# A change to a kernel

A Trainium2 kernel in raw Bass for eight cores. Each change is traced through the code before it is run; then its result is given, and at the end why.

## The inputs

From the reference program:

~~~python
kernel_name = 'mk_seq_postln_d1_jaxref_1024_2b0b7f'
~~~

The reference program's inputs, by name, type and shape, before any split over the cores:

~~~text
L0_attn_x: float32 [4, 4096, 1024]
L0_attn_W_in: float32 [1024, 3072]
L0_attn_b_in: float32 [3072]
L0_attn_k0: float32 [1, 1024, 128]
L0_attn_k1: float32 [1, 1024, 128]
L0_attn_gamma: float32 [1024]
L0_attn_beta: float32 [1024]
L0_attn_W_out: float32 [1024, 1024]
L0_attn_b_out: float32 [1024]
L0_ffn_norm1_w: float32 [1024]
L0_ffn_w1: float32 [4096, 1024]
L0_ffn_act_scale: float32 [1]
L0_ffn_act_bias: float32 [1]
L0_ffn_norm2_w: float32 [4096]
L0_ffn_w2: float32 [1024, 4096]
~~~

## The kernel

This version passes the check below.

~~~python
import numpy as np
import ml_dtypes
import concourse.bass as bass
import concourse.mybir as mybir
from concourse.bass_utils import run_bass_kernel_spmd
F32 = mybir.dt.float32
BF16 = mybir.dt.bfloat16
F16 = mybir.dt.float16
F8 = mybir.dt.float8e4
OP = mybir.AluOpType
ACT = mybir.ActivationFunctionType
AX = mybir.AxisListType.X
BFnp = ml_dtypes.bfloat16
D = 1024
OPROJ = 3072
HID = 4096
KS = 128
TILE = 128
NHALO = 2
NT = 16
NALL = NHALO + NT
NWELEM = float(HID * D)
_TRIG_NAMES = ("wf1a", "wf1b", "wf2a", "wf2b", "winv1", "nwinv1", "winv2",
               "mc", "mi", "mb")
def _phase_pair(phase_int, sgn):
    P = np.mod(phase_int, 256).astype(np.int64)
    S = np.asarray(sgn, np.float64).copy()
    quarter = (P % 64 == 0)
    v0 = np.select([P == 0, P == 64, P == 128, P == 192], [0.0, 1.0, 0.0, -1.0])
    S = np.where(quarter, S * v0, S)
    P = np.where(quarter, 64, P)
    return P.astype(np.float32), S.astype(np.float32)
def _host_consts():
    N = 256
    t = np.arange(N)[:, None]
    f = np.arange(128)[None, :]
    c = {}
    def put(name, phase, sgn):
        P, S = _phase_pair(phase, np.broadcast_to(np.asarray(sgn, np.float64),
                                                  P0.shape))
        c["P_" + name] = P
        c["SGN_" + name] = S
    P0 = np.zeros((128, 128))
    put("wf1a", t[:128] * f + 64, 1.0)
    put("wf1b", t[128:] * f + 64, 1.0)
    ph = t * f
    ph[:, 0:1] = 128 * t + 64
    sg = np.full((N, 128), -1.0)
    sg[:, 0] = 1.0
    put("wf2a", ph[:128], sg[:128])
    put("wf2b", ph[128:], sg[128:])
    fr = np.arange(128)[:, None]
    j = np.arange(128, 256)[None, :]
    ph1 = fr * j + 64
    sg1 = np.where(fr == 0, 1.0 / N, 2.0 / N) * np.ones_like(j, dtype=np.float64)
    put("winv1", ph1, sg1)
    put("nwinv1", ph1, -sg1)
    ph2 = fr * j
    ph2[0:1, :] = 128 * j + 64
    sg2 = np.full((128, 128), -2.0 / N)
    sg2[0, :] = 1.0 / N
    put("winv2", ph2, sg2)
    kk = np.arange(KS)[:, None]
    put("mc", kk * f + 64, 1.0)
    phi = kk * f
    sgi = np.full((KS, 128), -1.0)
    sgi[:, 0] = 0.0
    put("mi", phi, sgi)
    phb = kk * f + 64
    phb[:, 0:1] = 128 * kk + 64
    put("mb", phb, 1.0)
    c["trig_p"] = np.concatenate([c.pop("P_" + n) for n in _TRIG_NAMES], axis=1).astype(BFnp)
    c["trig_s"] = np.concatenate([c.pop("SGN_" + n) for n in _TRIG_NAMES], axis=1).astype(BFnp)
    c["ones_sq"] = np.ones((128, 128), np.float32)
    return c
NKEEP = 3
_CONST_SPECS = (("trig_p", [128, 1280], BF16), ("trig_s", [128, 1280], BF16),
                ("ones_sq", [128, 128], F32))
_ENGS = ("tensor", "vector", "scalar", "gpsimd", "sync")
_DMA_LANES = {"DS": 12, "DQ": 16}
_SEMS = (("T", "V", "S", "Q")
         + tuple(f"DS{i}" for i in range(_DMA_LANES["DS"]))
         + tuple(f"DQ{i}" for i in range(_DMA_LANES["DQ"])))
_INC = {"tensor": "T", "vector": "V", "scalar": "S", "gpsimd": "Q"}
class Sch:
    def __init__(self):
        self.ops = {e: [] for e in _ENGS}
        self.cnt = {s: 0 for s in _SEMS}
        self.lane = {"DS": 0, "DQ": 0}
    @staticmethod
    def _flat(toks):
        out = []
        def rec(d):
            if not d:
                return
            if isinstance(d, tuple) and len(d) == 2 and isinstance(d[0], str):
                out.append(d)
                return
            for x in d:
                rec(x)
        rec(tuple(toks))
        return tuple(out)
    def op(self, eng, fn, after=(), inc=True):
        sem = _INC[eng] if inc else None
        if sem:
            self.cnt[sem] += 1
        self.ops[eng].append((fn, self._flat(after), sem, 1))
        return (sem, self.cnt[sem]) if sem else None
    def dma(self, eng, out, in_, after=(), **kw):
        q = "DQ" if eng == "gpsimd" else "DS"
        sem = f"{q}{self.lane[q]}"
        self.lane[q] = (self.lane[q] + 1) % _DMA_LANES[q]
        after = self._flat(after)
        if self.cnt[sem] > 0:
            after = after + ((sem, self.cnt[sem]),)
        self.cnt[sem] += 16
        self.ops[eng].append((lambda e: e.dma_start(out=out, in_=in_, **kw), after, sem, 16))
        return (sem, self.cnt[sem])
    def everything(self):
        return tuple((s, v) for s, v in self.cnt.items() if v > 0)
    def replay(self, eng_name, e, sems):
        waited = {}
        for fn, after, sem, by in self.ops[eng_name]:
            need = {}
            for s, v in after:
                if waited.get(s, 0) < v:
                    waited[s] = v
                    need[s] = v
            need = list(need.items())
            for s, v in need[:-1]:
                e.wait_ge(sems[s], v)
            inst = fn(e)
            if need:
                inst.wait_op(sems[need[-1][0]], need[-1][1], "sem-ge")
            if sem:
                inst.then_inc(sems[sem], by)
class Arena:
    def __init__(self, nc):
        self.nc = nc
        self.base = (nc.sbuf_base + 31) // 32 * 32
        self.total = nc.sbuf_top - self.base
        self.cur = 0
    def alloc(self, name, shape, dtype):
        per_part = int(np.prod(shape[1:])) * mybir.dt.size(dtype)
        off = (self.cur + 31) // 32 * 32
        self.cur = off + per_part
        assert self.cur <= self.total, \
            f"SBUF arena overflow at {name}: {self.cur} > {self.total}"
        return self.nc.alloc_sbuf_tensor_at(name, shape, dtype,
                                            offset=self.base + off)
def build_nc():
    nc = bass.Bass("TRN2", target_bir_lowering=False)
    dram = {}
    def din(name, shape, dtype=F32):
        dram[name] = nc.dram_tensor(name, shape, dtype, kind="ExternalInput").ap()
        return dram[name]
    x_own = din("x_own", [NT * TILE, D])
    x_halo = din("x_halo", [NHALO * TILE, D])
    hm = din("hm", [128, NHALO])
    W_in = din("W_in", [D, OPROJ])
    b_in = din("b_in", [1, OPROJ])
    kT_d = [din("k0_t", [KS, D]), din("k1_t", [KS, D])]
    gamma_t = din("gamma_t", [128, 8])
    beta_t = din("beta_t", [128, 8])
    W_out = din("W_out", [D, D])
    b_out = din("b_out", [1, D])
    nw1_r = din("nw1_r", [1, D])
    w1_t = din("w1_t", [D, HID])
    as_i = din("as_i", [1, 1])
    ab_i = din("ab_i", [1, 1])
    nw2_r = din("nw2_r", [1, HID])
    w2_t = din("w2_t", [HID, D])
    for cn, cs, cdt in _CONST_SPECS:
        din("c_" + cn, cs, cdt)
    out_d = nc.dram_tensor("out", [NT * TILE, D], F32, kind="ExternalOutput").ap()
    sc_xp = nc.dram_tensor("sc_xp", [NT * TILE, D], BF16, kind="Internal").ap()
    ar = Arena(nc)
    A = ar.alloc
    ones_sq = A("ones_sq", [128, 128], F32)
    trig = A("trig", [128, 7 * 128], BF16)
    hm_s = A("hm_s", [128, NHALO], F32)
    cc = A("cc", [128, 4], F32)
    asab = A("asab", [128, 2], F32)
    wsum = [A(f"wsum{i}", [128, 32], F32) for i in range(2)]
    wq = [A(f"wq{i}", [128, 4], F32) for i in range(2)]
    ln = {p: A("ln" + p, [128, 5 * NALL], F32) for p in "12"}
    xp_t = [A("xp0", [128, D], BF16)]
    stat = A("stat", [128, 8 * NT], F32)
    ch = A("ch", [128, 8 * 2 * NT], F32)
    mv3 = A("mv3", [128, 5 * NT], F32)
    bnst = A("bnst", [128, 24], F32)
    ss2 = A("ss2", [128, 4 * NT], F32)
    am2 = A("am2", [128, 4 * NT], F32)
    stg = [A(f"stg{i}", [128, 1024], F32) for i in range(2)]
    o_wq1 = ar.cur
    wq1 = A("wq1", [128, 8 * HID], F8)
    o_wq2 = ar.cur
    wq2a = A("wq2a", [128, 16 * D], F8)
    o_free = ar.cur
    Wg = [A(f"Wg{g}", [128, 8 * D], BF16) for g in range(3)]
    o_Wo = ar.cur
    Wo = A("Wo", [128, 8 * D], BF16)
    o_K = ar.cur
    Ktab = [[A(f"K{k}{n}", [128, D], BF16) for n in "CIB"] for k in range(2)]
    o_beff = ar.cur
    beff = [A(f"beff{g}", [128, D], BF16) for g in range(3)]
    bo = A("bo", [128, D], BF16)
    o_xr = ar.cur
    xr = [A(f"xr{i}", [128, D], F32) for i in range(6)]
    o_xn = ar.cur
    xn = A("xn", [128, D], BF16)
    sink = A("sink", [128, D], BF16)
    xnT = [A(f"xnT{i}", [128, D], BF16) for i in range(3)]
    o_v = ar.cur
    v_b = [A(f"v{i}", [128, D], BF16) for i in range(2)]
    x1_b = A("x1b", [128, D], BF16)
    o_x2 = ar.cur
    x2_b = A("x2b", [128, D], BF16)
    o_y1 = ar.cur
    y1 = [A(f"y1_{i}", [128, D], BF16) for i in range(2)]
    y2 = A("y2", [128, D], BF16)
    y2T = A("y2T", [128, D], BF16)
    Pb = [A(f"Pb{i}", [128, D], BF16) for i in range(4)]
    xpo = A("xpo", [128, D], BF16)
    ar.cur = o_wq1
    wst = [A(f"wst{i}", [128, D], F32) for i in range(8)]
    ar.cur = o_wq2
    stg += [A(f"stg{i}", [128, 1024], F32) for i in range(2, 6)]
    ar.cur = o_Wo
    wst += [A(f"wst{i}", [128, D], F32) for i in range(8, 12)]
    wst += stg[2:]
    ar.cur = o_y1
    acc = [A(f"acc{i}", [128, D], F32) for i in range(2)] + [stg[0]]
    ar.cur = o_free + 8 * D * 2
    tg = [A(f"tg{i}", [128, 1280], BF16) for i in range(2)]
    tg += [A(f"tg{i}", [128, 1280], F32) for i in range(2, 5)]
    ar.cur = o_x2
    trigk = A("trigk", [128, 3 * 128], F32)
    gamma_s = A("gamma_s", [128, 8], F32)
    beta_s = A("beta_s", [128, 8], F32)
    assert ar.cur <= o_x2 + D * 2
    ar.cur = o_free
    wq2b = A("wq2b", [128, 16 * D], F8)
    ar.cur = o_free + 8 * D
    t1 = [A("t1_0", [128, D], F32)]
    sqj = [A("sqj0", [128, D], BF16)]
    q16 = [A("q16_0", [128, D], F16)]
    assert ar.cur == o_free + 8 * D * 2
    t1.append(A("t1_1", [128, D], F32))
    sqj.append(A("sqj1", [128, D], BF16))
    q16 += [A(f"q16_{i}", [128, D], F16) for i in (1, 2)]
    xp_t += [A(f"xp{i}", [128, D], BF16) for i in (1, 2)]
    xq2o = [A("xq2o0", [128, D], BF16)]
    assert ar.cur == o_free + 16 * D * 2
    nw2r = A("nw2r", [128, HID], BF16)
    xq2o.append(A("xq2o1", [128, D], BF16))
    xq1T1 = A("xq1T1", [128, D], BF16)
    assert ar.cur <= o_free + 24 * D * 2
    ar.cur = o_K
    t2f = {2: A("t2f2", [128, D], F32)}
    ar.cur = o_K + 3 * D * 2
    t2f[3] = A("t2f3", [128, D], F32)
    ar.cur = o_beff
    t2f[0], t2f[1] = (A(f"t2f{i}", [128, D], F32) for i in range(2))
    ar.cur = o_xr
    stg += [A(f"stg{i}", [128, 1024], F32) for i in (6, 7)]
    r1s = [A(f"r1s{i}", [128, D], F32) for i in range(2)]
    ar.cur = o_xn
    xq1 = A("xq1", [128, D], BF16)
    nw1r = A("nw1r", [128, D], BF16)
    xq1T = [A("xq1T0", [128, D], BF16), xq1T1]
    ar.cur = o_v
    xq2T = [A(f"xq2T{i}", [128, D], BF16) for i in range(4)]
    assert ar.cur == o_y1
    out_t = A("outb", [128, D], F32)
    sch = Sch()
    op, dma = sch.op, sch.dma
    from contextlib import ExitStack
    ctx = ExitStack()
    ps = [ctx.enter_context(nc.psum_tensor(f"ps{i}", [128, 1024], F32)) for i in range(4)]
    sems = {s: ctx.enter_context(nc.semaphore("sem_" + s)) for s in _SEMS}
    free = {}
    F = free.get
    turn = [3, 0, 1, 2]
    def rot():
        i = turn.pop(0)
        turn.append(i)
        return i, F(f"ps{i}")
    def half(i, h):
        return ps[i][:, h * 512:(h + 1) * 512]
    def act(out, in_, func, after=(), **kw):
        return op("scalar", lambda e: e.activation(out, in_, func, **kw), after)
    def tt(out, a, b, o, after=()):
        return op("vector", lambda e: e.tensor_tensor(out, a, b, o), after)
    def ts(out, a, s1, s2, o0, o1=None, after=()):
        if o1 is None:
            return op("vector", lambda e: e.tensor_scalar(out, a, s1, None, o0), after)
        return op("vector", lambda e: e.tensor_scalar(out, a, s1, s2, o0, o1), after)
    def stt(out, a, s, b, o0, o1, after=()):
        return op("vector", lambda e: e.scalar_tensor_tensor(out, a, s, b, o0, o1), after)
    def table(sid, after=()):
        op("scalar", lambda e: e.add_instruction(mybir.InstLoadActFuncSet(
            name=nc.get_next_instruction_name(), act_func_set_id=sid, ins=[], outs=[])),
           after, inc=False)
    from concourse.hw_specs import get_activation_tables
    sin_set = log_set = None
    for _i, _funcs in enumerate(get_activation_tables(nc.m.arch).values()):
        fs = set(_funcs)
        if sin_set is None and ACT.Sin in fs:
            sin_set = _i
        if log_set is None and {ACT.Identity, ACT.Square, ACT.Relu, ACT.Abs, ACT.Sign,
                                ACT.Ln, ACT.Exp}.issubset(fs):
            log_set = _i
    MAGIC = 12582912.0
    tok_c = None
    for i, val in enumerate((1e-5, 1e-8, -MAGIC)):
        tok_c = op("vector", (lambda i, val: lambda e: e.memset(cc[:, i:i + 1], val))(i, val))
    eps5, eps8, nmagic = (cc[:, i:i + 1] for i in range(3))
    def xsrc(j):
        return x_halo[j * TILE:(j + 1) * TILE, :] if j < NHALO else \
            x_own[(j - NHALO) * TILE:(j - NHALO + 1) * TILE, :]
    tok_x, tok_ln1, tok_xn, tok_xnT, tok_xadd = {}, {}, {}, {}, {}
    tok_v, tok_x1, tok_x2, tok_y1, tok_y2, tok_y2T = {}, {}, {}, {}, {}, {}
    tok_r, tok_ln2, tok_st, out_ps = {}, {}, {}, {}
    def xload(j):
        tok_x[j] = dma("sync", xr[j % 6][:], xsrc(j), (F(f"xr{j % 6}"),))
    tok_tp = dma("sync", tg[0][:], dram["c_trig_p"])
    tok_bt = dma("sync", beta_s[:], beta_t)
    tok_gm = dma("sync", gamma_s[:], gamma_t)
    tok_bin = [None] * 3
    def bias_row(g):
        z = op("vector", lambda e: e.memset(acc[g][:], 0.0), (F("stg0") if g == 2 else None,))
        tok_bin[g] = dma("sync", acc[g][0:1, :], b_in[:, g * D:(g + 1) * D], (z,))
    bias_row(0)
    bias_row(1)
    tok_ts = dma("sync", tg[1][:], dram["c_trig_s"])
    xload(0)
    xload(1)
    tok_kT = [dma("sync", stg[k_][:], kT_d[k_]) for k_ in range(2)]
    tok_ones = dma("sync", ones_sq[:], dram["c_ones_sq"])
    tok_hm = dma("sync", hm_s[:], hm)
    tok_wst = [None] * 24
    def wst_load(p, after=()):
        g, c = divmod(p, 8)
        tok_wst[p] = dma("gpsimd", wst[p % 16][:],
                         W_in[c * 128:(c + 1) * 128, g * D:(g + 1) * D], after)
    for p in range(16):
        wst_load(p)
    _tp = 2.0 * np.pi
    _chi = float(np.float32(_tp / 256.0))
    _clo = float(np.float32(_tp / 256.0 - np.float64(_chi)))
    _thi = float(np.float32(_tp))
    _tlo = float(np.float32(_tp - np.float64(_thi)))
    tok_trig = {}
    def trig_sin():
        tP, tA, tB, tC = (tg[i][:] for i in (0, 2, 3, 4))
        k = ts(tA, tP, _chi, None, OP.mult, after=(tok_tp,))
        k = stt(tB, tP, _clo, tA, OP.mult, OP.add, (k,))
        k = ts(tA, tP, 128.5, None, OP.is_gt, after=(k,))
        k = stt(tC, tA, -_thi, tB, OP.mult, OP.add, (k,))
        k = stt(tB, tA, -_tlo, tC, OP.mult, OP.add, (k,))
        tok_trig["s"] = act(tC, tB, ACT.Sin, (k,))
        table(log_set)
    def trig_signs():
        k = tok_trig["s"]
        tok_trig["k"] = tt(trigk[:], tg[4][:, 896:1280], tg[1][:, 896:1280], OP.mult, (k, tok_ts))
        tok_trig["f"] = tt(trig[:], tg[4][:, 0:896], tg[1][:, 0:896], OP.mult)
        free["tg"] = tok_trig["f"]
    wf = {n: trig[:, i * 128:(i + 1) * 128] for i, n in enumerate(_TRIG_NAMES[:7])}
    km = [trigk[:, i * 128:(i + 1) * 128] for i in range(3)]
    def rsqrt(tmp, dst, src, n, eps, after):
        a = act(tmp, src, ACT.Ln, (after, tok_c), scale=1.0 / n, bias=eps)
        return act(dst, tmp, ACT.Exp, (a,), scale=-0.5)
    def ln_parts(pre, j, buf, dst, junk, after, dst_free=()):
        nmu, sq, lv, rs, nmr = (ln[pre][:, 5 * j + i:5 * j + i + 1] for i in range(5))
        a = act(junk[:], buf[:], ACT.Identity, after, scale=-1.0 / D, accum_out=nmu)
        if junk is sink:
            free["sink"] = a
        yield
        b = act(junk[:], buf[:], ACT.Square, (a, F("sink") if junk is sink else None), bias=nmu, accum_out=sq)
        if junk is sink:
            free["sink"] = b
        yield
        b = rsqrt(lv, rs, sq, D, eps5, b)
        b = act(nmr, nmu, ACT.Identity, (b,), scale=rs)
        yield act(dst[:], buf[:], ACT.Identity, (b, dst_free), scale=rs, bias=nmr)
    def ln1(j, between=(0, 0)):
        x, T = xr[j % 6], xnT[j % 3]
        n, name = (xpo, "xpo") if j in (1, 3) else (xn, "xn")
        parts = ln_parts("1", j, x, n, sink, (tok_x[j], F("sink")), F(name))
        for k in between:
            next(parts)
            work(k)
        tok_xn[j] = next(parts)
        if j < NHALO:
            free[f"xr{j % 6}"] = tok_xn[j]
        tok_xnT[j] = dma("sync", T[:].rearrange("p (j r) -> p j r", j=8), n[:],
                         (tok_xn[j], F(f"xnT{j % 3}")), transpose=True)
        free[name] = tok_xnT[j]
    tok_wg = [(), (), ()]
    tok_beff = [None] * 3
    tok_cast, tok_acc = [None] * 24, [None] * 24
    tok_wo = []
    def refill(p):
        both_ = (tok_cast[p], tok_acc[p])
        if not all(both_):
            return
        if p < 8:
            wst_load(p + 16, both_)
        elif p < 12:
            for c in (2 * (p - 8), 2 * (p - 8) + 1):
                tok_wo.append(dma("gpsimd", Wo[:, c * D:(c + 1) * D],
                                  W_out[c * 128:(c + 1) * 128, :], both_))
        elif p < 16:
            free[f"stg{p - 10}"] = both_
            job_load(first[p - 12])
        else:
            jload[p - 16] = dma("gpsimd", wst[p - 16][:], w_piece(0, p - 16)[0], both_)
    def cast(p):
        g, c = divmod(p, 8)
        dst, src, by = Wg[g][:, c * D:(c + 1) * D], wst[p % 16][:], gamma_s[:, c:c + 1]
        after = (tok_wst[p], tok_gm, F("tg") if g else None)
        if p % 2:
            tok_cast[p] = op("gpsimd", lambda e: e.tensor_scalar(dst, src, by, None, OP.mult),
                             after)
        else:
            tok_cast[p] = act(dst, src, ACT.Identity, after, scale=by)
        tok_wg[g] += (tok_cast[p],)
        refill(p)
    def beta_sum(p):
        g, c = divmod(p, 8)
        w = wst[p % 16]
        tok_acc[p] = stt(acc[g][:], w[:], beta_s[:, c:c + 1], acc[g][:], OP.mult, OP.add,
                         (tok_wst[p], tok_acc[p - 1] if c else (tok_bt, tok_bin[g])))
        refill(p)
    def bias(g):
        i, fr = rot()
        mm = None
        for h in range(2):
            mm = op("tensor", (lambda h: lambda e: e.matmul(
                half(i, h), ones_sq[:], acc[g][:, h * 512:(h + 1) * 512], start=True,
                stop=True))(h), (fr, tok_acc[8 * g + 7], tok_ones), inc=(h == 1))
        tok_beff[g] = act(beff[g][:], ps[i][:], ACT.Identity, (mm,))
        free[f"ps{i}"] = tok_beff[g]
        if g == 0:
            free["y1_0"] = free["y1_1"] = mm
        elif g == 1:
            free["y2"] = free["y2T"] = mm
        else:
            free["stg0"] = mm
            free["wst"] = (tok_cast[16:24], tok_acc[23])
            free["x2"] = (tok_K[0], tok_K[1], tok_cast[16:24], tok_acc[23])
    tok_K = [None, None]
    def filter_part(k_, n):
        i, fr = rot()
        mm = None
        for h in range(2):
            mm = op("tensor", (lambda h: lambda e: e.matmul(
                half(i, h), km[n], stg[k_][:, h * 512:(h + 1) * 512],
                start=True, stop=True))(h), (fr, tok_trig["k"], tok_kT[k_]), inc=(h == 1))
        tok_K[k_] = act(Ktab[k_][n][:], ps[i][:], ACT.Identity, (mm,))
        free[f"ps{i}"] = tok_K[k_]
        free[f"stg{k_}"] = mm
    def project(j, g):
        i, fr = rot()
        mm = None
        for h in range(2):
            for c in range(8):
                mm = op("tensor", (lambda h, c: lambda e: e.matmul(
                    half(i, h), xnT[j % 3][:, c * 128:(c + 1) * 128],
                    Wg[g][:, c * D + h * 512:c * D + (h + 1) * 512],
                    start=(c == 0), stop=(c == 7)))(h, c),
                    (tok_xnT[j], tok_wg[g], fr) if h == 0 and c == 0 else (),
                    inc=(h == 1 and c == 7))
        if g == (2 if j >= 2 else j):
            free[f"xnT{j % 3}"] = mm
        return i, mm
    v_ps = {}
    def proj_v(j, out=True):
        v_ps[j] = project(j, 0)
        if j == NALL - 1:
            free["Wg0"] = free["sqj0"] = free["t1_0"] = free["q16_0"] = v_ps[j][1]
        if out:
            proj_v_out(j)
    def proj_v_out(j):
        i, mm = v_ps[j]
        dst = v_b[j % 2]
        t = tt(dst[:], ps[i][:], beff[0][:], OP.add, (mm, tok_beff[0], F(f"v{j % 2}")))
        free[f"ps{i}"] = t
        if j < NHALO:
            t = ts(dst[:], dst[:], hm_s[:, j:j + 1], None, OP.mult, after=(t, tok_hm))
        tok_v[j] = t
    def proj_gate(j, g):
        i, mm = project(j, g)
        dst = (x1_b, x2_b)[g - 1]
        t = tt(dst[:], ps[i][:], beff[g][:], OP.add, (mm, tok_beff[g], F(f"x{g}")))
        free[f"ps{i}"] = t
        (tok_x1, tok_x2)[g - 1][j] = t
        if j == NALL - 1:
            seam(g, mm, t)
    def conv_fwd(k_, prev, cur, tp, tc):
        banks = []
        for a, b in (("wf1a", "wf1b"), ("wf2a", "wf2b")):
            i, fr = rot()
            mm = None
            for h in range(2):
                s = slice(h * 512, (h + 1) * 512)
                op("tensor", (lambda a, i, h, s: lambda e: e.matmul(
                    half(i, h), wf[a], prev[:, s], start=True, stop=False))(a, i, h, s),
                    (fr, tp, tok_trig["f"]), inc=False)
                mm = op("tensor", (lambda b, i, h, s: lambda e: e.matmul(
                    half(i, h), wf[b], cur[:, s], start=False, stop=True))(b, i, h, s),
                    (tc,), inc=(h == 1))
            banks.append((i, mm))
        return banks
    def conv_prod(k_, banks):
        toks = []
        for n, (re, tab) in enumerate(((0, 0), (0, 1), (1, 1), (1, 2))):
            i, mm = banks[re]
            toks.append(tt(Pb[n][:], ps[i][:], Ktab[k_][tab][:], OP.mult,
                           (mm, tok_K[k_], F(f"Pb{n}"))))
            free[f"ps{i}"] = toks[-1]
        free[f"K{k_}"] = toks[-1]
        return toks
    def conv_inv(toks):
        i, fr = rot()
        mm = None
        for n, w in enumerate(("winv1", "winv2", "nwinv1", "winv2")):
            for h in range(2):
                s = slice(h * 512, (h + 1) * 512)
                mm = op("tensor", (lambda n, w, h, s: lambda e: e.matmul(
                    half(i, h), wf[w], Pb[n][:, s], start=(n == 0), stop=(n == 3),
                    skip_group_check=True))(n, w, h, s),
                    (fr, toks[n]), inc=(n == 3 and h == 1))
        for n in range(4):
            free[f"Pb{n}"] = mm
        return i, mm
    def gate1(j, i, mm):
        tok_y1[j] = tt(y1[j % 2][:], ps[i][:], x1_b[:], OP.mult,
                       (mm, tok_x1[j], F(f"y1_{j % 2}")))
        free[f"ps{i}"] = tok_y1[j]
        free["x1"] = tok_y1[j]
    def gate2(j, i, mm):
        tok_y2[j] = tt(y2[:], ps[i][:], x2_b[:], OP.mult, (mm, tok_x2[j], F("y2")))
        free[f"ps{i}"] = tok_y2[j]
        free["x2"] = tok_y2[j]
        tok_y2T[j] = dma("sync", y2T[:].rearrange("p (j r) -> p j r", j=8), y2[:],
                         (tok_y2[j], F("y2T")), transpose=True)
        free["y2"] = tok_y2T[j]
    def project_out(j):
        i, fr = rot()
        mm = None
        for h in range(2):
            for c in range(8):
                mm = op("tensor", (lambda h, c: lambda e: e.matmul(
                    half(i, h), y2T[:, c * 128:(c + 1) * 128],
                    Wo[:, c * D + h * 512:c * D + (h + 1) * 512],
                    start=(c == 0), stop=(c == 7)))(h, c),
                    (tok_y2T[j], tok_wo, fr) if h == 0 and c == 0 else (),
                    inc=(h == 1 and c == 7))
        free["y2T"] = mm
        out_ps[j] = (i, mm)
    def residual(j):
        i, mm = out_ps[j]
        b = xr[j % 6]
        tok_r[j] = stt(b[:], b[:], 2.0, ps[i][:], OP.mult, OP.add, (mm, tok_xadd[j]))
        free[f"ps{i}"] = tok_r[j]
    def w_piece(w, n):
        if w == 0:
            c, dc = divmod(n, 8)
            return (w1_t[dc * 128:(dc + 1) * 128, c * 1024:(c + 1) * 1024],
                    wq1[:, dc * HID + c * 1024:dc * HID + (c + 1) * 1024])
        return (w2_t[n * 128:(n + 1) * 128, :],
                (wq2a, wq2b)[n // 16][:, (n % 16) * D:(n % 16 + 1) * D])
    w1_order = [8 * c + dc for dc in range(8) for c in range(4)]
    w2_order = list(range(NKEEP, 32)) + list(range(NKEEP))
    jobs = [("sum", 0, n) for n in range(32)] + [("sum", 1, n) for n in w2_order[:4]]
    for n in range(28):
        jobs += [("round", 0, w1_order[n]), ("sum", 1, w2_order[4 + n])]
    jobs += [("round", 0, n) for n in w1_order[28:]]
    jobs += [("round", 1, n) for n in range(32)]
    def kept(kind, w, n):
        return n < (8, NKEEP)[w]
    last_use = {2: -6, 3: -5, 4: -4, 5: -3, 1: -2, 0: -1, 6: 100, 7: 108}
    jbuf, jnext, first = [None] * 128, [None] * 128, []
    for k_, (kind, w, n) in enumerate(jobs):
        if kept(kind, w, n) and (w == 0 or kind == "round"):
            continue
        may = [b for b in range(8) if last_use[b] < k_]
        if kind == "round" and w == 1:
            may = [b for b in may if not 2 <= b < 6 or n < 4 * (b - 2)]
        b = min(may, key=lambda b: last_use[b])
        jbuf[k_] = b
        if last_use[b] < 0 or jbuf[last_use[b]] != b and b > 5:
            first.append(k_)
        else:
            jnext[last_use[b]] = k_
        last_use[b] = k_
        if kept(kind, w, n):
            last_use[b] = jobs.index(("round", w, n))
            jbuf[last_use[b]] = b
    jload = [None] * 128
    tok_wsum = [[None] * 32, [None] * 32]
    tok_wqd = {}
    tok_scale = [None, None]
    njob = [0]
    def job_buf(k_):
        kind, w, n = jobs[k_]
        return (wst[n], "wst") if kept(kind, w, n) and w == 0 else \
            (stg[jbuf[k_]], f"stg{jbuf[k_]}")
    def job_load(k_):
        kind, w, n = jobs[k_]
        buf, name = job_buf(k_)
        jload[k_] = dma("gpsimd", buf[:], w_piece(w, n)[0], (F(name),))
    tok_u = {}
    def whole(k_):
        kind, w, n = jobs[k_]
        if kind == "round" and k_ not in tok_u:
            assert tok_scale[w] and jload[k_]
            b = job_buf(k_)[0]
            tok_u[k_] = op("gpsimd", lambda e: e.tensor_scalar(
                b[:], b[:], wq[w][:, 1:2], MAGIC, OP.mult, OP.add), (jload[k_], tok_scale[w]))
    def work(count):
        for k_ in range(njob[0], min(128, njob[0] + count)):
            kind, w, n = jobs[k_]
            b, name = job_buf(k_)
            whole(k_)
            if k_ + 1 < 128 and tok_scale[jobs[k_ + 1][1]]:
                whole(k_ + 1)
            if kind == "sum" and kept(kind, w, n):
                t = act(sink[:], b[:], ACT.Abs, (jload[k_], F("sink")),
                        accum_out=wsum[w][:, n:n + 1])
                free["sink"] = tok_wsum[w][n] = jload[jobs.index(("round", w, n))] = t
                continue
            if kind == "sum":
                t = act(b[:], b[:], ACT.Abs, (jload[k_],), accum_out=wsum[w][:, n:n + 1])
                tok_wsum[w][n] = t
            else:
                dst = w_piece(w, n)[1]
                if w == 0:
                    over = free["wst"], None if n < 8 else tok_wqd[0, n % 8]
                else:
                    over = F(f"stg{2 + n // 4}") if n < 16 else \
                        free["Wg0"] if n < 24 else free["q1_0"]
                t = act(dst, b[:], ACT.Sign, (tok_u[k_], tok_c, over), bias=nmagic,
                        saturate=False)
                tok_wqd[w, n] = t
            if name != "wst":
                free[name] = t
                if jnext[k_] is not None:
                    job_load(jnext[k_])
        njob[0] = min(128, njob[0] + count)
    def mean_a(w):
        free[f"tot{w}"] = op("vector", lambda e: e.reduce_sum(
            wq[w][:, 0:1], wsum[w][:], axis=AX), tuple(tok_wsum[w]))
    def mean_b(w):
        i, fr = rot()
        mm = op("tensor", lambda e: e.matmul(ps[i][:, 0:1], ones_sq[:], wq[w][:, 0:1],
                                             start=True, stop=True), (fr, free[f"tot{w}"]))
        t = ts(wq[w][:, 2:3], ps[i][:, 0:1], 1.0 / NWELEM, 1e-5, OP.mult, OP.max, (mm,))
        free[f"ps{i}"] = t
        tok_scale[w] = op("vector", lambda e: e.reciprocal(wq[w][:, 1:2], wq[w][:, 2:3]), (t,))
    def wdone(w):
        return tuple(tok_wqd[w, n] for n in range(32))
    def col(buf, n, t, i):
        return buf[:, n * t + i:n * t + i + 1]
    def round_to(dst, src, m_col, toks, h=None):
        if h is None:
            h = 1 + n16[0] % 2
            n16[0] += 1
        a = ts(q16[h][:], src, m_col, 1536.0, OP.mult, OP.add, (toks, F(f"q16_{h}")))
        free[f"q16_{h}"] = b = ts(dst[0][:], q16[h][:], -1536.0, None, OP.add,
                                  after=(a, F(dst[1])))
        return a, b
    def scales(t, pre, amax, w, rs_tok, amax_tok):
        lv, rs, c, ic, m, kk = (col(ch, 8, 2 * t + pre, i) for i in range(6))
        cts = ts(c, amax, rs, 1e-5, OP.mult, OP.max, (rs_tok, amax_tok))
        a = op("vector", lambda e: e.reciprocal(ic, c), (cts,))
        tm = ts(m, ic, rs, 127.0, OP.mult, OP.mult, (a,))
        tk = ts(kk, c, wq[w][:, 2:3], 1.0 / 127.0, OP.mult, OP.mult)
        return {"m": m, "tm": tm, "k": kk, "tk": tk}
    tok_nw2 = []
    U, Dn = {}, {}
    n16 = [0]
    def xp_load(t):
        U[t] = {"ld": dma("sync", xp_t[t % 3][:], sc_xp[t * TILE:(t + 1) * TILE, :],
                          (F(f"xp{t % 3}"), tok_st[t + NHALO]))}
    def quant1_act(t):
        d = U[t]
        k = min(t, 1)
        ss = col(stat, 8, t, 0)
        d["sq"] = free[f"sqj{k}"] = act(sqj[k][:], xp_t[t % 3][:], ACT.Square,
                                        (d["ld"], F(f"sqj{k}")), accum_out=ss)
        d["rs"] = rsqrt(col(ch, 8, 2 * t, 0), col(ch, 8, 2 * t, 1), ss, D, eps8, d["sq"])
    def quant1_dve(t):
        d = U[t]
        k = min(t, 1)
        am = col(stat, 8, t, 1)
        b = tt(t1[k][:], xp_t[t % 3][:], nw1r[:], OP.mult, (d["ld"], tok_nw1[0], F(f"t1_{k}")))
        c = op("vector", lambda e: e.reduce_max(am, t1[k][:], axis=AX,
                                                apply_absolute_value=True), (b,))
        d.update(scales(t, 0, am, 0, d["rs"], c))
        free[f"t1_{k}"], q = round_to((xq1, "xq1"), t1[k][:], d["m"], (d["tm"], b),
                                      0 if t == 0 else None)
        if t == 0:
            free["q1_0"] = (d["sq"], q)
        d["xT"] = dma("sync", xq1T[t % 2][:].rearrange("p (j r) -> p j r", j=8), xq1[:],
                      (q, F(f"xq1T{t % 2}")), transpose=True)
        free["xq1"] = d["xT"]
    def quant1(t):
        quant1_act(t)
        quant1_dve(t)
    def up_mm(t, c, i):
        d = U[t]
        mm = None
        for h in range(2):
            for dc in range(8):
                o = dc * HID + c * 1024 + h * 512
                mm = op("tensor", (lambda dc, h, o: lambda e: e.matmul(
                    half(i, h), xq1T[t % 2][:, dc * 128:(dc + 1) * 128], wq1[:, o:o + 512],
                    start=(dc == 0), stop=(dc == 7)))(dc, h, o),
                    (d["xT"], F(f"ps{i}"), wdone(0) if t == 0 and c == 0 else None)
                    if h == 0 and dc == 0 else (), inc=(h == 1 and dc == 7))
        if c == 3:
            free[f"xq1T{t % 2}"] = mm
        d[c] = (i, mm)
    def up_act(t, c):
        d = U[t]
        i, mm = d[c]
        r = r1s[c % 2]
        free[f"ps{i}"] = a = act(r[:], ps[i][:], ACT.Relu, (mm, d["tk"], F(f"r1s{c % 2}")),
                                 scale=d["k"])
        a = act(r[:], r[:], ACT.Square, (a,))
        a = act(t2f[c][:], r[:], ACT.Identity, (a, tok_as, tok_ab, F(f"t2f{c}")),
                scale=asab[:, 0:1], bias=asab[:, 1:2])
        a = act(sqj[1][:], t2f[c][:], ACT.Square, (a, F("sqj1")), accum_out=col(ss2, 4, t, c))
        free["sqj1"] = a
        d["a", c] = a
    def up_dve(t, c):
        a = U[t]["a", c]
        b = tt(t2f[c][:], t2f[c][:], nw2r[:, c * 1024:(c + 1) * 1024], OP.mult, (a, tok_nw2[0]))
        m = op("vector", lambda e: e.reduce_max(col(am2, 4, t, c), t2f[c][:], axis=AX,
                                                apply_absolute_value=True), (b,))
        e_ = Dn.setdefault(t, {"ss": [], "t": [], "am": [], "xT": []})
        e_["ss"].append(a)
        e_["t"].append(b)
        e_["am"].append(m)
    def up(t, c, i):
        up_mm(t, c, i)
        up_act(t, c)
        up_dve(t, c)
    def quant2(t):
        d = Dn[t]
        ss, am = col(stat, 8, t, 2), col(stat, 8, t, 3)
        a = op("vector", lambda e: e.reduce_sum(ss, ss2[:, 4 * t:4 * t + 4], axis=AX),
               tuple(d["ss"]))
        b = op("vector", lambda e: e.reduce_max(am, am2[:, 4 * t:4 * t + 4], axis=AX),
               tuple(d["am"]))
        a = rsqrt(col(ch, 8, 2 * t + 1, 0), col(ch, 8, 2 * t + 1, 1), ss, HID, eps8, a)
        d.update(scales(t, 1, am, 1, a, b))
    def round2(t, c):
        d = Dn[t]
        o = xq2o[c % 2]
        free[f"t2f{c}"], q = round_to((o, f"xq2o{c % 2}"), t2f[c][:], d["m"], (d["tm"], d["t"][c]))
        x = dma("sync", xq2T[c][:].rearrange("p (j r) -> p j r", j=8), o[:],
                (q, F(f"xq2T{c}")), transpose=True)
        free[f"xq2o{c % 2}"] = x
        d["xT"].append(x)
    def down(t, c):
        i = 2 + t % 2
        d = Dn[t]
        mm = None
        for h in range(2):
            for q in range(8):
                n = c * 8 + q
                o = (n % 16) * D + h * 512
                mm = op("tensor", (lambda q, n, h, o: lambda e: e.matmul(
                    half(i, h), xq2T[c][:, q * 128:(q + 1) * 128],
                    (wq2a, wq2b)[n // 16][:, o:o + 512], start=(c == 0 and q == 0),
                    stop=(c == 3 and q == 7), skip_group_check=True))(q, n, h, o),
                    (d["xT"][c], F(f"ps{i}") if c == 0 else None, wdone(1) if t == 0 else None)
                    if h == 0 and q == 0 else (), inc=(h == 1 and q == 7))
        free[f"xq2T{c}"] = mm
        d["mm"] = mm
    def add_stats(t):
        d = Dn[t]
        i = 2 + t % 2
        a = stt(out_t[:], ps[i][:], d["k"], xp_t[t % 3][:], OP.mult, OP.add,
                (d["mm"], d["tk"], F("outb")))
        free[f"ps{i}"] = a
        free[f"xp{t % 3}"] = a
        bs = bnst[:, 12 * (t % 2):12 * (t % 2) + 12]
        for h in range(2):
            b = op("vector", (lambda h: lambda e: e.bn_stats(
                bs[:, h * 6:(h + 1) * 6], out_t[:, h * 512:(h + 1) * 512]))(h), (a,))
        b = op("vector", lambda e: e.bn_aggr(mv3[:, 5 * t:5 * t + 2], bs), (b,))
        d["mv"] = ts(mv3[:, 5 * t:5 * t + 1], mv3[:, 5 * t:5 * t + 1], -1.0, None, OP.mult,
                     after=(b,))
    def norm(t):
        nmu, var, lv, rs, nmr = (col(mv3, 5, t, i) for i in range(5))
        a = rsqrt(lv, rs, var, 1, eps5, Dn[t]["mv"])
        a = act(nmr, nmu, ACT.Identity, (a,), scale=rs)
        a = act(out_t[:], out_t[:], ACT.Identity, (a,), bias=nmr, scale=rs)
        free["outb"] = dma("sync", out_d[t * TILE:(t + 1) * TILE, :], out_t[:], (a,))
    def seam(g, mm, t):
        for b in (("t1_1", "sqj1", "q16_1", "q16_2", "xp1", "xp2", "xq2o0") if g == 1 else
                  ("xq2o1", "xq1T1")):
            free[b] = mm
        if g == 2:
            tok_nw2.append(dma("gpsimd", nw2r[:], nw2_r[0, :].partition_broadcast(128), (mm,)))
            free["t2f0"] = free["t2f1"] = (t, tok_xadd[NALL - 1])
    def ln2(j, between=(0, 0)):
        b = xr[j % 6]
        parts = ln_parts("2", j, b, xpo, xpo, (tok_r[j], F("xpo")))
        for k in between:
            next(parts)
            work(k)
        free[f"xr{j % 6}"] = t = next(parts)
        if j + 6 < NALL:
            xload(j + 6)
        tok_st[j] = dma("sync", sc_xp[(j - NHALO) * TILE:(j - NHALO + 1) * TILE, :], xpo[:], (t,))
        free["xpo"] = tok_st[j]
    def first_fwd(i):
        f1 = conv_fwd(0, v_b[(i - 1) % 2], v_b[i % 2], tok_v[i - 1], tok_v[i])
        free[f"v{(i + 1) % 2}"] = free["v"] = f1[1][1]
        return conv_prod(0, f1)
    def first_inv(i, p1):
        gate1(i, *conv_inv(p1))
    def bias_out(j):
        tok_xadd[j] = op("gpsimd", lambda e: e.tensor_tensor(
            xr[j % 6][:], xr[j % 6][:], bo[:], OP.add), (tok_xn[j], tok_boh))
    def step(i, mean=None):
        if mean is not None:
            mean_a(mean)
        proj_gate(i, 1)
        if mean is not None:
            mean_b(mean)
        f2 = conv_fwd(1, y1[(i - 2) % 2], y1[(i - 1) % 2], tok_y1[i - 2], tok_y1[i - 1])
        free[f"y1_{i % 2}"] = f2[1][1]
        p2 = conv_prod(1, f2)
        if i == 3:
            bias(2)
            job_load(first[5])
        proj_gate(i - 1, 2)
        if i + 2 < NALL:
            ln1(i + 2, (1, 1))
        work(2)
        if i == NALL - 3:
            tok_nw1.append(dma("gpsimd", nw1r[:], nw1_r[0, :].partition_broadcast(128),
                               (F("sink"),)))
        if i == NALL - 2:
            xp_load(0)
            free["xq1"], free["xq1T0"] = F("xn"), F("xnT0")
        if i == NALL - 1:
            xp_load(1)
        r2 = conv_inv(p2)
        if NHALO <= i - 2:
            project_out(i - 2)
        gate2(i - 1, *r2)
        if NHALO <= i - 2:
            residual(i - 2)
        p1 = first_fwd(i)
        if i + 1 < NALL:
            proj_v(i + 1)
        else:
            proj_gate(i, 2)
            free["r1s0"], free["r1s1"] = F("xr2"), F("xr3")
            free["t2f2"] = F("K0")
            up_mm(0, 0, rot()[0])
        if i == NALL - 2:
            ln2(i - 2)
            quant1_act(0)
            work(8)
        else:
            if NHALO <= i - 2:
                ln2(i - 2, (1, 1) if i + 1 < NALL else (0, 0))
                late = {NALL - 4: 6, NALL - 3: 7}.get(i)
                if late:
                    free[f"stg{late}"] = F(f"xr{late - 6}")
                    job_load([k_ for k_ in first if jbuf[k_] == late][0])
            else:
                work(6)
            if i + 1 < NALL:
                work(2)
            else:
                up_act(0, 0)
                quant1_act(1)
                work(3)
        first_inv(i, p1)
        if i + 1 < NALL:
            bias_out(i + 1)
        if i == NALL - 2:
            quant1_dve(0)
    def last_step():
        i = NALL
        project_out(i - 2)
        f2 = conv_fwd(1, y1[(i - 2) % 2], y1[(i - 1) % 2], tok_y1[i - 2], tok_y1[i - 1])
        free[f"y1_{i % 2}"] = f2[1][1]
        residual(i - 2)
        p2 = conv_prod(1, f2)
        free["t2f3"] = F("K1")
        up_mm(0, 1, rot()[0])
        up_act(0, 1)
        r2 = conv_inv(p2)
        gate2(i - 1, *r2)
        ln2(i - 2)
        quant1_dve(1)
        up_dve(0, 0)
        up_mm(0, 2, rot()[0])
        up_act(0, 2)
        up_dve(0, 1)
        up_mm(0, 3, rot()[0])
        up_act(0, 3)
        project_out(i - 1)
        work(128)
        up_dve(0, 2)
        up_dve(0, 3)
    tok_nw1 = []
    def both(*ps_):
        for p in ps_:
            cast(p)
            beta_sum(p)
    table(sin_set)
    cast(0)
    cast(1)
    trig_sin()
    beta_sum(0)
    trig_signs()
    beta_sum(1)
    both(2, 3)
    ln1(0)
    xload(2)
    both(4, 5)
    ln1(1)
    xload(3)
    filter_part(0, 0)
    both(6, 7)
    filter_part(0, 1)
    filter_part(0, 2)
    bias_row(2)
    both(8, 9)
    ln1(2)
    xload(4)
    tok_bo = dma("gpsimd", bo[:], b_out[0, :].partition_broadcast(128))
    both(10, 11)
    proj_v(0, False)
    proj_v(1, False)
    both(12)
    bias(0)
    filter_part(1, 0)
    proj_v_out(0)
    proj_v_out(1)
    filter_part(1, 1)
    filter_part(1, 2)
    p1 = first_fwd(1)
    both(13, 14)
    ln1(3)
    for j_ in (5, 6, 7):
        xload(j_)
    both(15)
    job_load(first[4])
    proj_v(2)
    bias(1)
    proj_gate(1, 1)
    both(16, 17)
    first_inv(1, p1)
    proj_gate(2, 1)
    both(18, 19)
    ln1(4)
    p1 = first_fwd(2)
    both(20, 21)
    proj_v(3)
    first_inv(2, p1)
    both(22, 23)
    tok_as = dma("sync", asab[:, 0:1], as_i[0, :].partition_broadcast(128))
    tok_ab = dma("sync", asab[:, 1:2], ab_i[0, :].partition_broadcast(128))
    tok_boh = op("gpsimd", lambda e: e.tensor_scalar(bo[:], bo[:], 0.5, None, OP.mult),
                 (tok_bo,))
    bias_out(2)
    bias_out(3)
    done_sum = [False, False]
    last_sum = [max(k_ for k_, jb in enumerate(jobs) if jb[:2] == ("sum", w)) for w in range(2)]
    for i in range(3, NALL):
        mean = None
        for w in range(2):
            if njob[0] > last_sum[w] and not done_sum[w]:
                mean, done_sum[w] = w, True
        step(i, mean)
    last_step()
    assert njob[0] == 128 and all(done_sum)
    for c in range(2):
        free[f"xq2T{c}"] = free["v"]
    free["xq2T2"], free["xq2T3"] = free["x1"], free["x2"]
    free["outb"] = (F("y1_0"), F("y1_1"))
    for s in range(1, NT + 2):
        t, p, o = s, s - 1, s - 2
        if 0 <= p < NT:
            quant2(p)
            for c in range(3):
                round2(p, c)
        if s == 1:
            residual(NALL - 1)
        if 0 <= o < NT:
            add_stats(o)
        if t + 1 < NT:
            xp_load(t + 1)
        if t < NT:
            up(t, 0, 0)
            up(t, 1, 1)
        if s == 1:
            ln2(NALL - 1)
        if 0 <= o < NT:
            norm(o)
        if 0 <= p < NT:
            down(p, 0)
            round2(p, 3)
        if t + 1 < NT:
            quant1(t + 1)
        if t < NT:
            up(t, 2, 0)
        if 0 <= p < NT:
            down(p, 1)
        if t < NT:
            up(t, 3, 1)
        if 0 <= p < NT:
            down(p, 2)
            down(p, 3)
    final = sch.everything()
    with nc.Block() as block:
        @block.sync
        def _(e):
            sch.replay("sync", e, sems)
            for s, v in final:
                e.wait_ge(sems[s], v)
        @block.tensor
        def _(e):
            sch.replay("tensor", e, sems)
        @block.vector
        def _(e):
            sch.replay("vector", e, sems)
        @block.scalar
        def _(e):
            sch.replay("scalar", e, sems)
        @block.gpsimd
        def _(e):
            sch.replay("gpsimd", e, sems)
    ctx.close()
    return nc
def kernel(L0_attn_x, L0_attn_W_in, L0_attn_b_in, L0_attn_k0, L0_attn_k1,
           L0_attn_gamma, L0_attn_beta, L0_attn_W_out, L0_attn_b_out,
           L0_ffn_norm1_w, L0_ffn_w1, L0_ffn_act_scale, L0_ffn_act_bias,
           L0_ffn_norm2_w, L0_ffn_w2):
    x = np.ascontiguousarray(np.asarray(L0_attn_x, dtype=np.float32))
    B, T, _ = x.shape
    consts = _host_consts()
    nc = build_nc()
    shared = {
        "W_in": np.ascontiguousarray(np.asarray(L0_attn_W_in, np.float32)),
        "b_in": np.ascontiguousarray(np.asarray(L0_attn_b_in, np.float32)).reshape(1, OPROJ),
        "k0_t": np.ascontiguousarray(np.asarray(L0_attn_k0, np.float32).reshape(D, KS).T),
        "k1_t": np.ascontiguousarray(np.asarray(L0_attn_k1, np.float32).reshape(D, KS).T),
        "gamma_t": np.ascontiguousarray(
            np.asarray(L0_attn_gamma, np.float32).reshape(8, 128).T),
        "beta_t": np.ascontiguousarray(
            np.asarray(L0_attn_beta, np.float32).reshape(8, 128).T),
        "W_out": np.ascontiguousarray(np.asarray(L0_attn_W_out, np.float32)),
        "b_out": np.ascontiguousarray(np.asarray(L0_attn_b_out, np.float32)).reshape(1, D),
        "nw1_r": np.ascontiguousarray(np.asarray(L0_ffn_norm1_w, np.float32)).reshape(1, D),
        "w1_t": np.ascontiguousarray(np.asarray(L0_ffn_w1, np.float32).T),
        "as_i": np.ascontiguousarray(np.asarray(L0_ffn_act_scale, np.float32)).reshape(1, 1),
        "ab_i": np.ascontiguousarray(np.asarray(L0_ffn_act_bias, np.float32)).reshape(1, 1),
        "nw2_r": np.ascontiguousarray(np.asarray(L0_ffn_norm2_w, np.float32)).reshape(1, HID),
        "w2_t": np.ascontiguousarray(np.asarray(L0_ffn_w2, np.float32).T),
    }
    for cn, _s, _dt in _CONST_SPECS:
        shared["c_" + cn] = consts[cn]
    zeros_halo = np.zeros((NHALO * TILE, D), np.float32)
    hm0 = np.zeros((128, NHALO), np.float32)
    hm1 = np.ones((128, NHALO), np.float32)
    in_maps = []
    for core in range(8):
        b, h = core // 2, core % 2
        s = h * (NT * TILE)
        m = dict(shared)
        m["x_own"] = np.ascontiguousarray(x[b, s:s + NT * TILE])
        if h == 0:
            m["x_halo"] = zeros_halo
            m["hm"] = hm0
        else:
            m["x_halo"] = np.ascontiguousarray(x[b, s - NHALO * TILE:s])
            m["hm"] = hm1
        in_maps.append(m)
    res = run_bass_kernel_spmd(nc, in_maps, core_ids=list(range(8)))
    out = np.empty((B, T, D), res.results[0]["out"].dtype)
    for core in range(8):
        b, h = core // 2, core % 2
        s = h * (NT * TILE)
        out[b, s:s + NT * TILE] = res.results[core]["out"]
    return out
~~~

## The check

Each version is built for the chip and then run in the instruction-level simulator with its race detector on. The run must end, and the outputs must be finite and agree with the reference within bounds. A version can fail by a data race, a semaphore race, a deadlock, NaN or inf, wrong values, a read of memory that it has not written, or a refusal by the build. The simulator fills memory that was never written with NaN and refuses most reads of bytes that still belong to an earlier tile. The race detector takes semaphore waits and drains, with what follows from them, as order. Queue order serves between TensorE's matmuls and transposes, except in the row-tile case below; on another engine it does not order a compute instruction's write after an earlier compute instruction's read, whatever the distance. It also counts as data races, when nothing orders them, two engines on one PSUM bank and 32-partition quadrant, reads included; two matmuls from different row tiles of one tiling mode into one bank and quadrant; and two Pool instructions in which different Q7 cores both read or both write the same 16 partitions, the cores being counted from each operand's start partition. A wait on an engine's compute instruction covers its earlier compute instructions. Most reads of SBUF or PSUM bytes last written under another tensor's name are refused, padding included.

## Change 1, to the kernel above

~~~diff
--- before.py
+++ after.py
@@ -72,10 +72,11 @@
     c["trig_p"] = np.concatenate([c.pop("P_" + n) for n in _TRIG_NAMES], axis=1).astype(BFnp)
     c["trig_s"] = np.concatenate([c.pop("SGN_" + n) for n in _TRIG_NAMES], axis=1).astype(BFnp)
     c["ones_sq"] = np.ones((128, 128), np.float32)
+    c["ident"] = np.eye(128).astype(BFnp)
     return c
 NKEEP = 3
 _CONST_SPECS = (("trig_p", [128, 1280], BF16), ("trig_s", [128, 1280], BF16),
-                ("ones_sq", [128, 128], F32))
+                ("ones_sq", [128, 128], F32), ("ident", [128, 128], BF16))
 _ENGS = ("tensor", "vector", "scalar", "gpsimd", "sync")
 _DMA_LANES = {"DS": 12, "DQ": 16}
 _SEMS = (("T", "V", "S", "Q")
@@ -238,6 +239,7 @@
     trigk = A("trigk", [128, 3 * 128], F32)
     gamma_s = A("gamma_s", [128, 8], F32)
     beta_s = A("beta_s", [128, 8], F32)
+    ident = A("ident", [128, 128], BF16)
     assert ar.cur <= o_x2 + D * 2
     ar.cur = o_free
     wq2b = A("wq2b", [128, 16 * D], F8)
@@ -334,9 +336,12 @@
     bias_row(0)
     bias_row(1)
     tok_ts = dma("sync", tg[1][:], dram["c_trig_s"])
+    tok_id = dma("sync", ident[:], dram["c_ident"])
     xload(0)
     xload(1)
     tok_kT = [dma("sync", stg[k_][:], kT_d[k_]) for k_ in range(2)]
+    xload(2)
+    xload(3)
     tok_ones = dma("sync", ones_sq[:], dram["c_ones_sq"])
     tok_hm = dma("sync", hm_s[:], hm)
     tok_wst = [None] * 24
@@ -394,9 +399,27 @@
         tok_xn[j] = next(parts)
         if j < NHALO:
             free[f"xr{j % 6}"] = tok_xn[j]
+        if j < 4:
+            return
         tok_xnT[j] = dma("sync", T[:].rearrange("p (j r) -> p j r", j=8), n[:],
                          (tok_xn[j], F(f"xnT{j % 3}")), transpose=True)
         free[name] = tok_xnT[j]
+    def flip(j):
+        i, fr = rot()
+        n, name = (xpo, "xpo") if j in (1, 3) else (xn, "xn")
+        mm = None
+        for c in range(8):
+            mm = op("tensor", (lambda c: lambda e: e.matmul(
+                ps[i][:, c * 128:(c + 1) * 128], n[:, c * 128:(c + 1) * 128], ident[:],
+                start=True, stop=True))(c), (fr, tok_xn[j], tok_id) if c == 0 else (),
+                inc=(c == 7))
+        free[name] = free["ident"] = mm
+        after = (mm, F(f"xnT{j % 3}"))
+        if j < 2:
+            tok_xnT[j] = ts(xnT[j % 3][:], ps[i][:], 1.0, None, OP.mult, after=after)
+        else:
+            tok_xnT[j] = act(xnT[j % 3][:], ps[i][:], ACT.Identity, after)
+        free[f"ps{i}"] = tok_xnT[j]
     tok_wg = [(), (), ()]
     tok_beff = [None] * 3
     tok_cast, tok_acc = [None] * 24, [None] * 24
@@ -420,7 +443,7 @@
         g, c = divmod(p, 8)
         dst, src, by = Wg[g][:, c * D:(c + 1) * D], wst[p % 16][:], gamma_s[:, c:c + 1]
         after = (tok_wst[p], tok_gm, F("tg") if g else None)
-        if p % 2:
+        if p % 4 == 3:
             tok_cast[p] = op("gpsimd", lambda e: e.tensor_scalar(dst, src, by, None, OP.mult),
                              after)
         else:
@@ -449,7 +472,7 @@
         else:
             free["stg0"] = mm
             free["wst"] = (tok_cast[16:24], tok_acc[23])
-            free["x2"] = (tok_K[0], tok_K[1], tok_cast[16:24], tok_acc[23])
+            free["x2"] = (F("ident"), tok_K[0], tok_K[1], tok_cast[16:24], tok_acc[23])
     tok_K = [None, None]
     def filter_part(k_, n):
         i, fr = rot()
@@ -903,8 +926,8 @@
         up_act(0, 1)
         r2 = conv_inv(p2)
         gate2(i - 1, *r2)
+        quant1_dve(1)
         ln2(i - 2)
-        quant1_dve(1)
         up_dve(0, 0)
         up_mm(0, 2, rot()[0])
         up_act(0, 2)
@@ -912,9 +935,11 @@
         up_mm(0, 3, rot()[0])
         up_act(0, 3)
         project_out(i - 1)
-        work(128)
+        work(2)
         up_dve(0, 2)
         up_dve(0, 3)
+        quant2(0)
+        work(128)
     tok_nw1 = []
     def both(*ps_):
         for p in ps_:
@@ -927,48 +952,51 @@
     beta_sum(0)
     trig_signs()
     beta_sum(1)
+    ln1(0)
     both(2, 3)
-    ln1(0)
-    xload(2)
-    both(4, 5)
+    flip(0)
+    both(4)
+    filter_part(0, 0)
     ln1(1)
-    xload(3)
-    filter_part(0, 0)
-    both(6, 7)
+    both(5)
     filter_part(0, 1)
     filter_part(0, 2)
+    both(6, 7)
     bias_row(2)
-    both(8, 9)
+    flip(1)
+    proj_v(0, False)
+    proj_v(1, False)
+    both(8, 9, 10, 11)
+    tok_bo = dma("gpsimd", bo[:], b_out[0, :].partition_broadcast(128))
     ln1(2)
     xload(4)
-    tok_bo = dma("gpsimd", bo[:], b_out[0, :].partition_broadcast(128))
-    both(10, 11)
-    proj_v(0, False)
-    proj_v(1, False)
     both(12)
     bias(0)
     filter_part(1, 0)
     proj_v_out(0)
     proj_v_out(1)
-    filter_part(1, 1)
-    filter_part(1, 2)
+    flip(2)
+    both(13)
     p1 = first_fwd(1)
-    both(13, 14)
+    both(14)
     ln1(3)
     for j_ in (5, 6, 7):
         xload(j_)
     both(15)
-    job_load(first[4])
     proj_v(2)
+    flip(3)
     bias(1)
     proj_gate(1, 1)
     both(16, 17)
+    filter_part(1, 1)
     first_inv(1, p1)
     proj_gate(2, 1)
     both(18, 19)
     ln1(4)
     p1 = first_fwd(2)
     both(20, 21)
+    filter_part(1, 2)
+    job_load(first[4])
     proj_v(3)
     first_inv(2, p1)
     both(22, 23)
@@ -995,7 +1023,8 @@
     for s in range(1, NT + 2):
         t, p, o = s, s - 1, s - 2
         if 0 <= p < NT:
-            quant2(p)
+            if p:
+                quant2(p)
             for c in range(3):
                 round2(p, c)
         if s == 1:
~~~

### Trace

1. The diff, in order.
- `_host_consts`, `_CONST_SPECS`: a new BF16 input `ident` [128,128].
- Arena: `ident` follows `beta_s` inside the x2_b bytes.
- Sync DMAs: `tok_id` is added; `xload(2)`, `xload(3)` move up.
- `ln1`: for j < 4 it returns before the DMA transpose. New `flip(j)` does eight identity matmuls into ps[i], then a DVE (j<2) or ACT evacuation to xnT[j%3].
- `cast`: gpsimd takes p%4==3 instead of odd p.
- `bias(2)`: `free["x2"]` gains `F("ident")`.
- `last_step`: `quant1_dve(1)` goes before `ln2`; `work(128)` is split into `work(2)` and a later `work(128)`; `quant2(0)` moves in.
- Startup: ln1, flip, filter_part, proj_v and `job_load(first[4])` are reordered.
- Tail loop: `if p: quant2(p)`.

2. Space. trigk takes 3·128·4 = 1536 bytes, gamma_s and beta_s 32 each, giving 1600, which is a multiple of 32. ident adds 256, so 1856, and the assert allows D*2 = 2048. It does not reach y1. The bytes belong to x2_b by address; x2_b is first written by `proj_gate(2, 2)` in `step(3)`.

3. Can x2_b be written while ident is still read? `step(3)` calls `bias(2)` just before `proj_gate(i - 1, 2)`, and `bias(2)` evaluates `F("ident")`. The last `flip(3)` was traced in startup, so the value is its final matmul token. gamma_s and beta_s readers are in tok_cast[16:24] and tok_acc[23]. trigk readers are under tok_K[1], whose last activation waits for the PE. filter_part(1,2) also precedes step 3, so tok_K[1] is the last one. Closed.

4. What does flip compute? Operands are lhsT = n[:, c*128:(c+1)*128], bf16 in SBUF, and rhs = ident, bf16; output [128 features,128 tokens] fp32 at column c*128. That is the `p (j r)` layout of the DMA transpose with j = c. Multiplying by one and summing zeros is exact, and bf16 values return to bf16 unchanged. Each ps tile has 1024 fp32 columns, two banks, four matmuls per bank, none crossing 512. Every `start=True` clears a whole bank's bits; does it lose earlier chunks? The Trainium skill, page on PSUM, says only bits are cleared, not data, and names four 128×128 transposes packed so as fine because nothing accumulates. Each group has start and stop, so none stays open.

5. Bank rotation. `turn` starts 3,0,1,2. New startup order: flip(0) 3; filter(0,0..2) 0,1,2; flip(1) 3; proj_v(0) 0; proj_v(1) 1; bias(0) 2; filter(1,0) 3; then the outs free 0 and 1; flip(2) 0; first_fwd(1) 1,2; proj_v(2) 3; flip(3) 0; bias(1) 1; proj_gate(1,1) 2; filter(1,1) 3; first_inv(1) 0; proj_gate(2,1) 1; first_fwd(2) 2,3; filter(1,2) 0; proj_v(3) 1; first_inv(2) 2. Is any bank handed out before its free is recorded? The deferred holders are 0 and 1, and only 2 and 3 are taken before `proj_v_out`. Every other user records free before the index returns. Four flips are one full turn, so step(3) still begins at 3, as before, and later phases are unshifted.

6. The normalised rows. ln1(0) writes xn, ln1(1) xpo. ln1(2) rewrites xn with F("xn") = flip(0)'s matmul, traced earlier. ln1(3) rewrites xpo after flip(1). ln1(4) waits on flip(2), and ln2(2) in step(4) on flip(3). Each flip follows its ln1 in program order, so `tok_xn[j]` exists. The wait sits on c == 0 and the PE is in order; the increment is on c == 7.

7. xnT slots. flip(0), flip(1), flip(2) write slots 0,1,2 first. flip(3) writes slot 0 with F("xnT0"), set by proj_v(0), traced before. ln1(4)'s DMA writes slot 1 with the token of proj_gate(1,1), also earlier. Projections wait on tok_xnT[j], a V or S token now instead of a DMA one; `_flat` takes either. DVE and ACT may read PSUM and write bf16 SBUF, so the evacuations are legal. The PE's next write to that ps waits for them.

8. Casts. p = 3, 7, 11,... go to gpsimd, the rest to ACT; cast(1) is now an Identity activation before trig_sin, like cast(0). All tokens enter tok_wg and refill's `both_`, whatever the engine. proj_v(0) is traced after both(6, 7), so tok_wg[0] has eight entries; proj_gate(1,1) follows both(15), so tok_wg[1] is full too. Casts with g > 0 keep F("tg"), set by trig_signs before cast(8).

9. Filters and stg. first_fwd(1) and first_fwd(2) use only Ktab[0], complete early. Ktab[1] is read first in step(3), after filter_part(1,2). Buffer choice by last_use gives first[0..3] stg2–5, first[4] stg1, first[5] stg0. `job_load(first[4])` has moved behind filter_part(1,2), so F("stg1") is the last reading matmul; left in its old place it would have been early. bias_row(2) memsets stg0 after filter(0,2), whose token it takes. Job 0's work starts only in step(3).

10. Early loads. xr2 and xr3 have no previous owner. xload(6), xload(7) wait for tok_xn[0], tok_xn[1]. The DS lanes wrap at 12, and `dma` waits on its lane's former count, so a lane's counts stay distinct. Does any queue block forever? Every awaited token comes from an operation traced earlier, so no cycle can form.

11. last_step. Jobs before it: step 3 does 12, steps 4–15 eight each, 96, step 16 ten, step 17 five: 123. `work(2)` does 123 and 124, `work(128)` the last three; the assert holds. quant2(0) needs four Dn[0] entries: up_dve(0,0..3) all precede it. Its `scales` reads wq[1][:,2:3], written in mean_b(1) during a step. The loop then skips p = 0 only; p = 1 to 15 are still computed. quant1_dve(1) before ln2 touches xq1, t1_1, q16 and xq1T1; ln2 touches xr and xpo, disjoint, and quant1_act(1) was traced in step 17.

12. Weighing. No fault was found. The riskiest new access is x2_b's overwrite of ident; next is stg1's reload, closed by its moved call. The forecast is that the version passes.

Verdict before the run: it passes the check (chance of passing: 92 in 100).

### Result

The version passed the check. It also gave the right result on a Trainium2 chip.

## Why change 1 passed

A near version failed with a data race:

~~~text
PsumBankConflict: PSUM bank conflict (core 0): DVE READ(ps0) and the earlier PE WRITE(ps0) both use PSUM bank 0, partitions 0-31, and nothing orders them: the earlier instruction is PE instruction #65 and engine DVE is only synchronized with PE instructions through #56.
Prior Instruction I-704 :  PE Matmult wait:S[sem_DS10]>=16 out=[dt.float32@ps0_set:[[1024, 128], [1, 512]]] in=[dt.float32@stg1_62_set:[[1024, 128], [1, 512]], dt.float32@trigk_126_set:[[384, 128], [1, 128]]] start_tensor_calc=True stop_tensor_calc=True tile_size=(128, 128) tile_position=(0, 0) 
[cut]
~~~

From that version to this one:

~~~diff
--- before.py
+++ after.py
@@ -973,8 +973,8 @@
     both(12)
     bias(0)
-    flip(2)
     filter_part(1, 0)
     proj_v_out(0)
     proj_v_out(1)
+    flip(2)
     both(13)
     p1 = first_fwd(1)
~~~

The easiest place to break was PSUM rotation around the two deferred evacuations. `proj_v(0, False)` and `proj_v(1, False)` leave results in ps0 and ps1, and `free["ps0"]` is renewed only in `proj_v_out`. `rot()` hands out the next index with whatever token is recorded; it does not know that a bank is still to be read. After `bias(0)` takes ps2, only one more call, which gets ps3, is safe before the outs. Here `filter_part(1, 0)` takes ps3, both `proj_v_out` calls follow, and `flip(2)` then takes ps0 with the DVE add's token.

The near version put `flip(2)` first. It took ps3, so `filter_part(1, 0)` took ps0 with a stale token. The message shows this: a PE write of ps0 from stg1 and trigk, waiting on sem_DS10, which by lane count is the load of `kT_d[1]`. The DVE read is `proj_v_out(0)`, whose waits are `v_ps[0]`'s matmul and `tok_beff[0]`; the latter reaches the PE only through `bias(0)`'s last matmul, #56 by count, while the filter's first is #65. The message calls the filter's write the earlier of the two, so wrong values would be likely too (not run separately).

The deciding rule comes from the check and message: two engines on one bank and quadrant need an order. The Trainium skill's PSUM page says that the chip reports such a collision rather than arbitrating it. The shown version also ran right on the chip.

The trace in hindsight. Step 5 decided it: its rotation is right, and "only 2 and 3 are taken before `proj_v_out`" is exactly what the near version violated, by taking ps3 and then ps0. Step 12 named ident's overwrite as the riskiest access instead, but the near failure lay in the banks. The recounted numbers hold: 1856 of 2048 bytes, 123 jobs before `last_step`, three left after `work(2)`. The result settles the identity-matmul packing of step 4 and the PSUM evacuations of step 7, in the simulator and on the chip.

To carry over. When a change adds a user to a rotating set of PSUM tiles, replay the rotation through every point where an evacuation is traced later than its matmuls, and check that no call receives that tile before its free token is renewed.
